# A change to a kernel

A Trainium2 kernel in raw Bass. Each change is traced through the code before it is run; then its result is given, and at the end why.

## The inputs

From the reference program:

~~~python
kernel_name = 'mk_early_fusion_embed_d2_tok_img768_r4_f2d255'
~~~

The reference program's inputs, by name, type and shape:

~~~text
x: float32 [4, 3, 512, 192]
x_txt: int32 [4, 128]
L0_tok_freq_bands: float32 [6]
L0_tok_W: float32 [192, 6912]
L0_txt_emb: float32 [8000, 192]
L0_txt_norm_w: float32 [2, 192]
L0_txt_in_proj_w: float32 [2, 192, 768]
L0_txt_conv_w: float32 [2, 384, 1, 4]
L0_txt_conv_b: float32 [2, 384]
L0_txt_x_proj_w: float32 [2, 384, 44]
L0_txt_dt_proj_w: float32 [2, 12, 384]
L0_txt_dt_proj_b: float32 [2, 384]
L0_txt_A_log: float32 [2, 384, 16]
L0_txt_D: float32 [2, 384]
L0_txt_out_proj_w: float32 [2, 384, 192]
L0_attn_w_qkv: float32 [576, 192]
L0_attn_b_qkv: float32 [576]
L0_attn_w_proj: float32 [192, 192]
L0_attn_b_proj: float32 [192]
L0_attn_projection: float32 [64, 16]
L0_ffn_Wqkv: float32 [192, 576]
L0_ffn_Wproj: float32 [192, 192]
L0_ffn_Wrouter: float32 [192, 8]
L0_ffn_W1: float32 [8, 192, 768]
L0_ffn_W2: float32 [8, 768, 192]
L0_ffn_ln1_g: float32 [192]
L0_ffn_ln1_b: float32 [192]
L0_ffn_ln2_g: float32 [192]
L0_ffn_ln2_b: float32 [192]
L1_attn_w_qkv: float32 [192, 576]
L1_attn_w_proj: float32 [192, 192]
L1_attn_b_proj: float32 [192]
L1_attn_fir_short_w: float32 [12, 16, 3]
L1_attn_fir_long_w: float32 [12, 16, 7]
L1_attn_mix: float32 [12, 12]
L1_attn_w_prune: float32 [192, 60]
L1_attn_b_prune: float32 [60]
L1_attn_w_g1: float32 [192, 192]
L1_attn_b_g1: float32 [192]
L1_attn_w_g2: float32 [192, 12]
L1_attn_b_g2: float32 [12]
L1_attn_w_id: float32 [192, 192]
L1_attn_id_static_logit: float32 [12]
L1_attn_w_idgate: float32 [192, 12]
L1_attn_b_idgate: float32 [12]
L1_ffn_gate_w: float32 [192, 8]
L1_ffn_gate_b: float32 [8]
L1_ffn_w1: float32 [8, 192, 768]
L1_ffn_b1: float32 [8, 768]
L1_ffn_w2: float32 [8, 768, 192]
L1_ffn_b2: float32 [8, 192]
~~~

## The kernel

This version passes the check below. Parts that the changes do not touch are left out, as marked.

~~~python
import math
from contextlib import ExitStack
import concourse.bass as bass
from concourse import mybir
F32 = mybir.dt.float32
I32 = mybir.dt.int32
ALU = mybir.AluOpType
ACT = mybir.ActivationFunctionType
AX = mybir.AxisListType
B = 4
NI = 512
NT = 128
N = NI + NT
P = 128
TB = N // P
TILES = B * TB
C = 192
CH = C // 2
H = 12
D = C // H
HALF = N // 2
EPS = 1e-5
ROUND = 1.5 * 2.0 ** 23
TWO_PI = 6.283185
class InOrder:
    def __init__(self, eng, own, per_turn=0):
        self.eng, self.own, self.per_turn, self.base, self.n = eng, own, per_turn, 0, 0
    def turn(self, i):
        self.base, self.n = i * self.per_turn, 0
    def step(self, ins):
        ins.then_inc(self.own, 1)
        self.n += 1
        self.eng.wait_ge(self.own, self.base + self.n)
    def announce(self, ins, sem, value):
        ins.then_inc(sem, 1)
        self.eng.wait_ge(sem, value)
    def count(self, ins):
        ins.then_inc(self.own, 1)
        self.n += 1
    def sem_step(self):
        self.eng.sem_inc(self.own, 1)
        self.n += 1
    def wait(self):
        self.eng.wait_ge(self.own, self.base + self.n)
    def ended(self):
        assert self.n == self.per_turn, (self.n, self.per_turn)
class Ring:
    def __init__(self, eng, banks, filled, taken, per_turn):
        self.eng, self.banks, self.filled, self.taken, self.per_turn = eng, banks, filled, taken, per_turn
        self.base, self.n = 0, 0
    def turn(self, i):
        assert self.n in (0, self.per_turn), (self.n, self.per_turn)
        self.base, self.n = i * self.per_turn, 0
    def bank(self):
        return self.banks[self.n % len(self.banks)]
    def free(self):
        self.eng.wait_ge(self.taken, self.base + self.n + 1)
        return self.bank()
    def fill(self, ins):
        ins.then_inc(self.filled, 1)
        self.n += 1
    def arrived(self, n=None):
        self.eng.wait_ge(self.taken, self.base + len(self.banks) + (self.n if n is None else n))
    def get(self):
        self.eng.wait_ge(self.filled, self.base + self.n + 1)
        return self.bank()
    def take(self, ins):
        ins.then_inc(self.taken, 1)
        self.n += 1
    def done(self):
        self.eng.wait_ge(self.taken, self.base + len(self.banks) + self.n)
    def ended(self):
        assert self.n == self.per_turn, (self.n, self.per_turn)
# ... lines 74 to 83 left out
    def sbuf(self, name, shape, dt=F32):
        return self.stack.enter_context(self.nc.sbuf_tensor(f"{self.stage}_{name}", shape, dt))
    def psum(self, name, shape, dt=F32):
        return self.stack.enter_context(self.nc.psum_tensor(f"{self.stage}_{name}", shape, dt))
# ... lines 88 to 90 left out
    def sems(self, *names):
        return [self.sem(n) for n in names]
# ... lines 93 to 102 left out
        turns = m.sbuf("turns", [P, 2, NI])
# ... lines 104 to 112 left out
        x_in = [x_in0, x_in1]
# ... lines 114 to 220 left out
def text_embedding(nc, h, ident, io):
    with Memory(nc, "txt") as m:
# ... lines 223 to 225 left out
        rows = m.sbuf("rows", [P, B], I32)
# ... lines 227 to 235 left out
        xn = m.sbuf("xn", [P, B, C])
# ... lines 237 to 254 left out
        bank = m.psum("bank", [P, 8, 512])
        XNT, XR, RES, XDB, DT, BN, CN, Y, OUT = 0, 2, 5, 0, 5, (0, 1), (5, 6), 2, 0
# ... lines 257 to 477 left out
        self.xn = m.sbuf(f"{name}_xn", [P, TB, C])
        self.xT = m.sbuf(f"{name}_xT", [CH, 2, N])
        self.var_ready = m.sem(f"{name}_var")
        self.rstd_ready = m.sem(f"{name}_rstd")
        self.xn_ready = m.sem(f"{name}_xn")
        self.psum_ready = m.sem(f"{name}_psum")
        self.xT_ready = m.sem(f"{name}_xT")
NORM_STEPS = 2 * TB + 2
def norm_rows(nc, dve, own, z, src, b, dst=None):
    dst = dst or (lambda s: z.xn[:, s, :])
# ... lines 488 to 502 left out
def transpose_rows(nc, pe, src, ident, bank, ready):
    for s in range(TB):
        for k in range(2):
            out = bank[0:CH, k, s * P:(s + 1) * P] if s < 4 else bank[0:CH, 2, k * P:(k + 1) * P]
            ins = nc.tensor.transpose(out, src(s, k), ident[:, :])
    ins.then_inc(ready, 1)
def copy_transposed(nc, bank, xT, ready, scale=None, shift=None):
    for k in range(2):
        for src, dst in ((bank[0:CH, k, :], xT[:, k, 0:4 * P]), (bank[0:CH, 2, k * P:(k + 1) * P], xT[:, k, 4 * P:])):
            if scale is None:
                ins = nc.scalar.activation(dst, src, ACT.Copy)
            else:
                ins = nc.scalar.activation(dst, src, ACT.Identity, scale=scale[:, k:k + 1], bias=shift[:, k:k + 1])
            ins.then_inc(ready, 1)
COPIES = 4
def load(sp, pairs, sem):
    for dst, src in pairs:
# ... lines 520 to 523 left out
GH = H // 2
# ... lines 525 to 538 left out
        ones = m.sbuf("ones", [1, P])
# ... lines 540 to 548 left out
        bank = m.psum("bank", [P, 8, 512])
        banks = (3, 4, 5, 6, 7)
        (loaded, set_up, filled, taken, attn_ready, aT_psum, aT_ready, h_ready, dve_own) = m.sems(
            *"loaded set_up filled taken attn_ready aT_psum aT_ready h_ready dve_own".split())
        pairs = ((w, io["perf_w"]), (bqk, io["perf_bqk"]), (bv, io["perf_bv"]), (wp, io["perf_wp"]), (bp, io["perf_bp"]),
                 (feat, io["perf_feat"]))
# ... lines 555 to 557 left out
            def _(sp):
                load(sp, pairs, loaded)
            @block.gpsimd
            def _(pool):
                nc.gpsimd.memset(v[:, :, :, :], 1.0).then_inc(set_up, 1)
                nc.gpsimd.memset(ctx[:, :, :], 0.0).then_inc(set_up, 1)
                nc.gpsimd.memset(ones[:, :], 1.0).then_inc(set_up, 1)
# ... lines 565 to 612 left out
            def _(act):
                with act.Fori(0, B) as b:
                    root(nc, act, z, b)
                    act.wait_ge(z.psum_ready, b + 1)
                    copy_transposed(nc, bank, z.xT, z.xT_ready)
                    act.wait_ge(aT_psum, b + 1)
                    copy_transposed(nc, bank, aT, aT_ready)
# ... lines 620 to 677 left out
PARTS = 3
# ... lines 679 to 681 left out
LOT = 4
# ... lines 683 to 695 left out
        ln = m.sbuf("ln", [CH, 2, 2])
        parts = m.sbuf("parts", [CH, 2, 2, PARTS, N], BF16)
        rest = m.sbuf("rest", [CH, HALF])
        bank = m.psum("bank", [P, 8, 512])
        banks = (3, 4, 5, 6, 7)
        (loaded, set_up, filled, taken, stored, dve_own) = m.sems(*"loaded set_up filled taken stored dve_own".split())
        pairs = ((wqk, io["att_wqk"]), (wv, io["att_wv"]), (ln, io["att_ln"]))
# ... lines 703 to 714 left out
            def _(pool):
                nc.gpsimd.memset(v[:, :, :, :], 1.0).then_inc(set_up, 1)
# ... lines 717 to 747 left out
            def _(act):
                act.wait_ge(loaded, LOADED)
                with act.Fori(0, B) as b:
                    root(nc, act, z0, b)
                    root(nc, act, z, b)
                    act.wait_ge(z.psum_ready, b + 1)
                    copy_transposed(nc, bank, z.xT, z.xT_ready, ln[:, 0, :], ln[:, 1, :])
# ... lines 755 to 782 left out
def softmax_attention(nc, x1, v, qk_rows, ident, io):
    with Memory(nc, "att") as m:
# ... lines 785 to 796 left out
        bank = m.psum("bank", [P, 8, 512])
        exp_banks, banks = (0, 2), (4, 6)
        (loaded, set_up, filled, taken, exp_filled, exp_taken, placed_ready, v_ready, lot_used, ones_ready, dve_own) = m.sems(
            *"loaded set_up filled taken exp_filled exp_taken placed_ready v_ready lot_used ones_ready dve_own".split())
        lot_in = m.sems(*(f"lot_in{i}" for i in range(LOTS)))
        LOT_IN = 16 * 2 * len(STACK)
        def two(slot, rows=P):
# ... lines 804 to 806 left out
        with nc.Block() as block:
# ... lines 808 to 819 left out
            def _(pool):
                nc.gpsimd.memset(k[ROWS:ALL_ROWS, :, :], 1.0).then_inc(ones_ready, 1)
                pool.wait_ge(ones_ready, 1)
                nc.gpsimd.memset(placed[:, :, :, :], 0.0).then_inc(set_up, 1)
            @block.vector
            def _(dve):
# ... lines 826 to 846 left out
                with dve.Fori(0, B) as b:
# ... lines 848 to 858 left out
                    for s in range(TB):
                        slot = ring.get()
                        row = x1[:, b * TB + s, :]
# ... lines 862 to 887 left out
            def _(pe):
# ... lines 889 to 893 left out
                pe.wait_ge(set_up, 2)
# ... lines 895 to 921 left out
                with pe.Fori(0, B) as b:
# ... lines 923 to 925 left out
                    for i in range(H + PV_LAG):
# ... lines 927 to 937 left out
                        if i >= PV_LAG:
# ... lines 939 to 941 left out
                            if head % LOT == LOT - 1:
                                pe.wait_ge(filled, ring.base + ring.n)
# ... lines 944 to 952 left out
                    for s in range(TB):
# ... lines 954 to 956 left out
                        ring.fill(ins)
                    ring.ended()
                    exps.ended()
def items_before(i):
    return sum((1 <= j <= H) + TB * (MAX_LAG <= j < H + MAX_LAG) for j in range(i)) + (1 <= i <= H)
# ... lines 962 to 1144 stand in the diff
STREAMS = 2 * B
PATHS = 5
SIDE = C + H + H * PATHS
SHORT, LONG = 3, 7
PAD = LONG - 1
MIX_ITEMS = 4 + TB + TB + 4 + TB + TB + 1
def mix_paths(nc, h, part, delta_weight, kq, k_rows, v_rows, ident, io):
    with Memory(nc, "mix") as m:
# ... lines 1153 to 1166 left out
        ones = m.sbuf("ones", [1, P])
# ... lines 1168 to 1175 left out
        hidden = m.sbuf("hidden", [CH, 2, N])
        top = m.sbuf("top", [P, TB, H])
        weights = m.sbuf("weights", [P, TB, H, PATHS])
        total = m.sbuf("total", [P, TB, H])
# ... lines 1180 to 1183 left out
        bank = m.psum("bank", [P, 8, 512])
        act_banks, banks = (0, 1, 2), (3, 4, 5, 6, 7)
        (loaded, set_up, mixer_ready, static_ready, filled, taken, act_filled, act_taken, norm2_ready, norm_ready, unit_ready,
         side_ready, dyn_ready, gap_ready, exp_ready, fir_ready, gate_raw, gate_ready, rows_stored, part_ready,
         dve_own) = m.sems(*(
             "loaded set_up mixer_ready static_ready filled taken act_filled act_taken norm2_ready norm_ready unit_ready "
             "side_ready dyn_ready gap_ready exp_ready fir_ready gate_raw gate_ready rows_stored part_ready dve_own").split())
        pairs = ((wq, io["mix_wq"]), (wkv, io["mix_wkv"]), (wside, io["mix_wside"]), (bside, io["mix_bside"]), (wg1, io["mix_wg1"]),
# ... lines 1192 to 1198 left out
        def weight(p):
            return weights[:, :, :, p]
        with nc.Block() as block:
            @block.sync
            def _(sp):
                load(sp, pairs, loaded)
                with sp.Fori(0, B) as b:
                    sp.wait_ge(unit_ready, b + 1)
                    sp.wait_ge(taken, b * MIX_ITEMS + len(banks) + 4 + TB)
                    for dram, buf in ((k_rows, unit[:, :, :]), (v_rows, kv[:, :, C:])):
                        sp.dma_start(dram[bass.ds(b * N, N), :].rearrange("(s p) c -> p s c", p=P), buf).then_inc(rows_stored, 16)
                sp.wait_ge(rows_stored, 32 * B + 32)
            @block.gpsimd
            def _(pool):
                pool.sem_inc(rows_stored, 32)
                nc.gpsimd.memset(vT[:, :, 0:PAD], 0.0).then_inc(set_up, 1)
                nc.gpsimd.memset(ones[:, :], 1.0).then_inc(set_up, 1)
            @block.vector
            def _(dve):
# ... lines 1218 to 1227 left out
                with dve.Fori(0, B) as b:
# ... lines 1229 to 1253 left out
                    logits = side[:, :, C + H:].rearrange("p s (h q) -> p s h q", q=PATHS)
# ... lines 1255 to 1262 left out
                    for half in range(2):
                        for which, first, n_taps in ((0, 0, SHORT), (1, SHORT, LONG)):
                            dst = fir[:, which, half, :]
                            for k in range(n_taps):
                                at = PAD - (n_taps - 1) + k
                                src, tap = vT[:, half, at:at + N], taps[:, half, first + k:first + k + 1]
# ... lines 1269 to 1398 left out
        bank = m.psum("bank", [CB, 2, 512])
        (block_ready, block_free, filled, taken, stored, a_in, zeroed, solved, back, dve_own) = m.sems(
            *"block_ready block_free filled taken stored a_in zeroed solved back dve_own".split())
# ... lines 1402 to 1470 left out
        update = m.sbuf("update", [CB, STREAMS, CK])
        K_T, T_T, Q_T, R_T, K = range(5)
        blocks = [m.sbuf(f"block{i}", [CB, 2, STREAMS, GH, CK]) for i in range(5)]
        bank = m.psum("bank", [CB, 8, 512])
# ... lines 1475 to 1580 left out
def project_paths(nc, h, part, delta_weight, o_rows, ident, io):
    with Memory(nc, "proj") as m:
# ... lines 1583 to 1587 left out
        ones = m.sbuf("ones", [1, P])
        bank = m.psum("bank", [P, 8, 512])
        banks = (3, 4, 5, 6, 7)
        (loaded, set_up, scaled, context_ready, cT_psum, cT_ready, filled, taken) = m.sems(
            *"loaded set_up scaled context_ready cT_psum cT_ready filled taken".split())
        pairs = ((wp, io["proj_w"]), (bp, io["proj_b"]))
        LOADED = 16 * (len(pairs) + B)
        with nc.Block() as block:
            @block.sync
            def _(sp):
                load(sp, pairs, loaded)
                for b in range(B):
                    sp.dma_start(delta[:, b * TB:(b + 1) * TB, :],
                                 o_rows[b * N:(b + 1) * N, :].rearrange("(s p) c -> p s c", p=P)).then_inc(loaded, 16)
            @block.gpsimd
            def _(pool):
                nc.gpsimd.memset(ones[:, :], 1.0).then_inc(set_up, 1)
            @block.vector
            def _(dve):
# ... lines 1607 to 1609 left out
                with dve.Fori(0, B) as b:
                    ring.turn(b)
                    here = bass.ds(b * TB, TB)
# ... lines 1613 to 1618 left out
                    for s in range(TB):
                        slot = ring.get()
                        row = h[:, b * TB + s, :]
# ... lines 1622 to 1624 left out
            def _(act):
                with act.Fori(0, B) as b:
                    act.wait_ge(cT_psum, b + 1)
                    copy_transposed(nc, bank, cT, cT_ready)
            @block.tensor
            def _(pe):
                ring = Ring(pe, banks, filled, taken, TB)
                pe.wait_ge(loaded, LOADED)
                pe.wait_ge(set_up, 1)
                with pe.Fori(0, B) as b:
# ... lines 1635 to 1637 left out
                    pe.wait_ge(cT_ready, b * COPIES + COPIES)
# ... lines 1639 to 1644 left out
def delta_attention(nc, h, part, ident, io):
    scratch = {k: nc.dram_tensor(k, (B * N, C), F32, kind="Internal").ap() for k in ("k_rows", "v_rows", "o_rows")}
    systems = {k: nc.dram_tensor(k, (GH * STREAMS * NC * CK, CK), F32, kind="Internal").ap() for k in ("g_rows", "t_rows")}
    with Memory(nc, "l1") as m:
        delta_weight = m.sbuf("delta_weight", [P, TILES, H])
        kq = m.sbuf("kq", [CH, 2, B, NC, 2 * CK])
        mask = m.sbuf("mask", [CB, GH])
        upto = m.sbuf("upto", [CB, CK])
        masks_in = m.sem("masks_in")
        with nc.Block() as block:
            @block.sync
            def _(sp):
                sp.wait_ge(masks_in, load(sp, ((mask, io["head_mask"]), (upto, io["upto"])), masks_in))
# ... lines 1658 to 1665 left out
def store(nc, h, out):
    with Memory(nc, "store") as m:
        stored = m.sem("stored")
        with nc.Block() as block:
            @block.sync
            def _(sp):
                rows = out.rearrange("b (s p) c -> p (b s) c", p=P)
                for b in range(B):
                    sp.dma_start(rows[:, b * TB:(b + 1) * TB, :], h[:, b * TB:(b + 1) * TB, :]).then_inc(stored, 16)
                sp.wait_ge(stored, 16 * B)
def program(nc, io, out):
    with Memory(nc, "all") as m:
        h = m.sbuf("h", [P, TILES, C])
        ident = m.sbuf("ident", [P, P])
        ident_in = m.sem("ident_in")
        with nc.Block() as block:
            @block.sync
            def _(sp):
                sp.dma_start(ident[:, :], io["ident"]).then_inc(ident_in, 16)
                sp.wait_ge(ident_in, 16)
        image_embedding(nc, h, io)
        text_embedding(nc, h, ident, io)
        performer(nc, h, ident, io)
        x1 = m.sbuf("x1", [P, TILES, C])
        with Memory(nc, "values") as n:
            v = n.sbuf("v", [P, TILES, H, DV])
            qk_rows = nc.dram_tensor("qk_rows", (B * 2 * PARTS, C, N), BF16, kind="Internal").ap()
            attention_operands(nc, h, x1, v, qk_rows, ident, io)
            softmax_attention(nc, x1, v, qk_rows, ident, io)
        experts(nc, h, x1, ident, io, True)
        delta_attention(nc, h, x1, ident, io)
        experts(nc, h, x1, ident, io, False)
        store(nc, h, out)
def layouts(i, np):
    a = {}
    flat = i["x"].reshape(B, NI, 3 * C).transpose(0, 2, 1)
    a["x"] = np.concatenate([flat[:, :512].reshape(B, 4, P, NI),
                             np.concatenate([flat[:, 512:], flat[:, 512:]], 1)[:, None]], 1).reshape(B * JC, P, NI)
    wt = i["L0_tok_W"].T.reshape(3 * C, 2 * BANDS, C)
    main = wt[:512].reshape(4, P, 2 * BANDS, C).transpose(1, 0, 2, 3).reshape(P, 8 * BANDS, C)
    last = np.concatenate([wt[512:, :BANDS], wt[512:, BANDS:]], 0)
# ... lines 1707 to 1734 left out
    bias = i["L0_attn_b_qkv"].reshape(3, 2, CH)
    a["perf_bqk"] = bias[0:2].transpose(2, 1, 0)
    a["perf_bv"] = i["L0_attn_b_qkv"][None, 2 * C:]
    a["perf_wp"] = halves(i["L0_attn_w_proj"].T)
    a["perf_bp"] = i["L0_attn_b_proj"][None]
    a["perf_feat"] = blocks(i["L0_attn_projection"])
    qkv = i["L0_ffn_Wqkv"].reshape(C, 3, H, D)
    a["att_wqk"] = halves(i["L0_ffn_Wqkv"][:, :2 * C])
# ... lines 1743 to 1748 stand in the diff
    a["moe_w1"] = halves(i["L0_ffn_W1"])
    a["moe_w2"] = i["L0_ffn_W2"].reshape(E, FFT, P, C).swapaxes(1, 2)
# ... lines 1751 to 1757 stand in the diff
    a["mix_wq"] = halves(w[:, :C])
    a["mix_wkv"] = halves(w[:, C:])
    a["mix_wside"] = halves(np.concatenate([i["L1_attn_w_id"], i["L1_attn_w_idgate"], i["L1_attn_w_prune"]], 1))
    a["mix_bside"] = np.concatenate([np.zeros(C, np.float32), i["L1_attn_b_idgate"], i["L1_attn_b_prune"]])[None]
    a["mix_wg1"] = halves(i["L1_attn_w_g1"])
    a["mix_bg1"] = vector(i["L1_attn_b_g1"])
# ... lines 1764 to 1775 left out
def kernel(**inputs):
# ... lines 1777 to 1781 left out
    io = {k: nc.dram_tensor(f"in_{k}", v.shape, mybir.dt.from_np(v.dtype), kind="ExternalInput").ap()
# ... lines 1783 to 1787 left out
~~~

## The check

Each version is built for the chip and then run in the instruction-level simulator with its race detector on. The run must end, and the outputs must be finite and agree with the reference within bounds. A version can fail by a data race, a semaphore race, a deadlock, NaN or inf, wrong values, a read of memory that it has not written, or a refusal by the build. The simulator fills memory that was never written with NaN and refuses most reads of bytes that still belong to an earlier tile.

## Change 1, to the kernel above

~~~diff
--- before.py
+++ after.py
@@ -962,183 +962,369 @@
 E = 8
 FF = 4 * C
 FFT = FF // P
-HIDDEN_ITEMS = E * 2 * FFT
-def experts(nc, h, x1, ident, io, top2):
-    name = "moe" if top2 else "ffn"
-    src = x1 if top2 else h
-    with Memory(nc, name) as m:
+WIDE = FF // 2
+def slots_for(k):
+    n = k * TILES + E - 1
+    return n + n % 2
+def route_tokens(nc, name, k, src, xn, where, share, table, x_rows, ident, ln, io):
+    slots = slots_for(k)
+    with Memory(nc, f"{name}_route") as m:
         z = Normed(m, "ln")
-        w1 = m.sbuf("w1", [CH, E, 2, FF])
-        w2 = m.sbuf("w2", [P, E, FFT, C])
         wr = m.sbuf("wr", [CH, 2, E])
+        br = m.sbuf("br", [1, E])
+        ones = m.sbuf("ones", [P, P])
+        earlier = m.sbuf("earlier", [P, P])
         before = m.sbuf("before", [P, E, E])
-        ln = m.sbuf("ln_gb", [CH, 2, 2])
-        b1 = m.sbuf("b1", [P, E, FFT])
-        b2 = m.sbuf("b2", [1, E, C])
-        br = m.sbuf("br", [1, E])
-        ones = m.sbuf("ones", [1, P])
-        hidden = m.sbuf("hidden", [P, 2, FFT, N])
-        logits = m.sbuf("logits", [P, TB, E])
-        above = m.sbuf("above", [P, TB, E, E])
-        ties = m.sbuf("ties", [P, TB, E, E])
-        rank = m.sbuf("rank", [P, TB, E])
-        first = m.sbuf("first", [P, TB, E])
-        second = m.sbuf("second", [P, TB, E])
-        best = m.sbuf("best", [P, 2, TB])
-        share = m.sbuf("share", [P, TB])
-        weight = m.sbuf("weight", [P, TB, E])
-        acc = m.sbuf("acc", [P, TB, C])
+        slot_no = m.sbuf("slot_no", [1, slots])
+        zeros = m.sbuf("zeros", [P, C])
+        logits = m.sbuf("logits", [P, TILES, E])
+        above = m.sbuf("above", [P, TILES, E, E])
+        ties = m.sbuf("ties", [P, TILES, E, E])
+        rank = m.sbuf("rank", [P, TILES, E])
+        chosen = m.sbuf("chosen", [P, k, TILES, E])
+        either = m.sbuf("either", [P, TILES, E])
+        best = m.sbuf("best", [P, 2, TILES])
+        ahead = m.sbuf("ahead", [P, TILES + 1, E])
+        used = m.sbuf("used", [P, E])
+        first_slot = m.sbuf("first_slot", [P, E + 1])
+        row = m.sbuf("row", [P, TILES, E])
+        picked = m.sbuf("picked", [P, k, TILES, E])
+        row_f = m.sbuf("row_f", [P, k, TILES])
+        passed = m.sbuf("passed", [1, slots, E])
+        expert_f = m.sbuf("expert_f", [1, slots + 2])
         bank = m.psum("bank", [P, 8, 512])
-        act_banks, banks = (0, 1, 2, 3), (4, 5, 6, 7)
-        ITEMS = 1 + E * TB
-        STEPS = NORM_STEPS + (16 if top2 else 4)
-        (loaded, weights_in, set_up, filled, taken, act_filled, act_taken, gap_ready, share_ready, h_ready, dve_own) = m.sems(
-            *"loaded weights_in set_up filled taken act_filled act_taken gap_ready share_ready h_ready dve_own".split())
-        pairs = ((wr, io[f"{name}_wr"]), (before, io["before"]))
-        pairs += ((ln, io["moe_ln"]),) if top2 else ((b1, io["ffn_b1"]), (b2, io["ffn_b2"]), (br, io["ffn_br"]))
+        LOGITS, EARLIER, TOTAL = 3, 4, 5
+        (loaded, set_up, zero_ready, zero_filled, logits_psum, logits_ready, gap_ready, exp_ready, chosen_ready, counted, where_ready,
+         kept, pool_own, scattered, dve_own, router_step) = m.sems(*(
+             "loaded set_up zero_ready zero_filled logits_psum logits_ready gap_ready exp_ready chosen_ready counted where_ready kept pool_own scattered "
+             "dve_own router_step").split())
+        pairs = ((wr, io[f"{name}_wr"]), (before, io["before"]), (earlier, io["earlier"]), (slot_no, io["slot_no"][:, 0:slots]))
+        if k == 1:
+            pairs += ((br, io["ffn_br"]),)
         LOADED = 16 * len(pairs)
         def other(ap):
-            return ap.unsqueeze(2).to_broadcast([P, TB, E, E])
+            return ap.unsqueeze(2).to_broadcast([P, TILES, E, E])
         def this(ap):
-            return ap.unsqueeze(3).to_broadcast([P, TB, E, E])
+            return ap.unsqueeze(3).to_broadcast([P, TILES, E, E])
         with nc.Block() as block:
             @block.sync
             def _(sp):
                 load(sp, pairs, loaded)
-                for e in range(E):
-                    sp.dma_start(w1[:, e, :, :], io[f"{name}_w1"][e]).then_inc(weights_in, 16)
-                    sp.dma_start(w2[:, e, :, :], io[f"{name}_w2"][e]).then_inc(weights_in, 16)
+                sp.wait_ge(zero_ready, 1)
+                sp.dma_start(x_rows.rearrange("(s p) c -> p s c", p=P), zeros[:, :].unsqueeze(1).to_broadcast([P, slots, C])).then_inc(zero_filled, 16)
             @block.gpsimd
             def _(pool):
+                nc.gpsimd.memset(zeros[:, :], 0.0).then_inc(zero_ready, 1)
                 nc.gpsimd.memset(ones[:, :], 1.0).then_inc(set_up, 1)
+                pool.sem_inc(kept, 1)
+                with pool.Fori(0, B) as b:
+                    pool.wait_ge(z.xn_ready, b * TB + TB)
+                    pool.sem_inc(pool_own, 1)
+                    nc.gpsimd.tensor_copy(xn[:, bass.ds(b * TB, TB), :], z.xn[:, :, :]).then_inc(kept, 1)
+                pool.wait_ge(kept, B + 1)
+                pool.wait_ge(zero_filled, 16)
+                pool.wait_ge(where_ready, 1)
+                pool.sem_inc(pool_own, 1)
+                for j in range(k):
+                    for t in range(TILES):
+                        nc.gpsimd.indirect_dma_start(out=x_rows, out_offset=bass.IndirectOffsetOnAxis(ap=where[:, j, t:t + 1], axis=0),
+                                                     in_=xn[:, t, :], in_offset=None).then_inc(scattered, 16)
+                pool.wait_ge(scattered, 16 * k * TILES)
             @block.vector
             def _(dve):
-                own = InOrder(dve, dve_own, STEPS)
-                ring = Ring(dve, banks, filled, taken, ITEMS)
-                dve.sem_inc(taken, len(banks))
-                dve.sem_inc(h_ready, 1)
+                own = InOrder(dve, dve_own, NORM_STEPS + 1)
+                dve.sem_inc(logits_ready, 1)
                 dve.wait_ge(loaded, LOADED)
                 with dve.Fori(0, B) as b:
                     own.turn(b)
-                    ring.turn(b)
-                    dve.wait_ge(h_ready, b * TB + 1)
+                    here = bass.ds(b * TB, TB)
+                    dve.wait_ge(kept, b + 1)
+                    own.sem_step()
                     norm_rows(nc, dve, own, z, lambda s: src[:, b * TB + s, :], b)
-                    slot = ring.get()
-                    ring.take(nc.vector.tensor_copy(logits[:, :, :], bank[:, slot, 0:TB * E].rearrange("p (s e) -> p s e", s=TB)))
-                    ring.done()
-                    own.count(nc.vector.tensor_tensor(above[:, :, :, :], other(logits[:, :, :]), this(logits[:, :, :]), ALU.is_gt))
-                    own.step(nc.vector.tensor_tensor(ties[:, :, :, :], other(logits[:, :, :]), this(logits[:, :, :]), ALU.is_equal))
-                    own.step(nc.vector.tensor_tensor(ties[:, :, :, :], ties[:, :, :, :],
-                                                     before[:, :, :].unsqueeze(1).to_broadcast([P, TB, E, E]), ALU.mult))
-                    own.step(nc.vector.tensor_tensor(above[:, :, :, :], above[:, :, :, :], ties[:, :, :, :], ALU.add))
-                    own_rank = nc.vector.tensor_reduce(rank[:, :, :], above[:, :, :, :], AX.X, ALU.add)
-                    if top2:
-                        own.step(own_rank)
-                        own.count(nc.vector.tensor_scalar(first[:, :, :], rank[:, :, :], 0.0, None, ALU.is_equal))
-                        own.step(nc.vector.tensor_scalar(second[:, :, :], rank[:, :, :], 1.0, None, ALU.is_equal))
-                        own.count(nc.vector.tensor_reduce(best[:, 0, :], logits[:, :, :], AX.X, ALU.max))
-                        own.step(nc.vector.tensor_tensor(weight[:, :, :], logits[:, :, :], second[:, :, :], ALU.mult))
-                        own.step(nc.vector.tensor_reduce(best[:, 1, :], weight[:, :, :], AX.X, ALU.add))
-                        nc.vector.tensor_tensor(share[:, :], best[:, 1, :], best[:, 0, :], ALU.subtract).then_inc(gap_ready, 1)
-                        dve.wait_ge(share_ready, b + 1)
-                        own.step(nc.vector.tensor_scalar(best[:, 0, :], share[:, :], 1.0, None, ALU.add))
-                        own.step(nc.vector.reciprocal(best[:, 0, :], best[:, 0, :]))
-                        own.step(nc.vector.tensor_tensor(best[:, 1, :], best[:, 0, :], share[:, :], ALU.mult))
-                        own.count(nc.vector.tensor_tensor(first[:, :, :], first[:, :, :], best[:, 0, :].unsqueeze(2).to_broadcast([P, TB, E]), ALU.mult))
-                        own.step(nc.vector.tensor_tensor(second[:, :, :], second[:, :, :], best[:, 1, :].unsqueeze(2).to_broadcast([P, TB, E]), ALU.mult))
-                        own.step(nc.vector.tensor_tensor(weight[:, :, :], first[:, :, :], second[:, :, :], ALU.add))
-                        base = lambda s: x1[:, b * TB + s, :]
-                    else:
-                        own_rank.then_inc(gap_ready, 1)
-                        dve.wait_ge(gap_ready, b + 1)
-                        nc.vector.tensor_scalar(weight[:, :, :], rank[:, :, :], 0.0, None, ALU.is_equal).then_inc(share_ready, 1)
-                        dve.wait_ge(share_ready, b + 1)
-                    for e in range(E):
-                        for s in range(TB):
-                            slot = ring.get()
-                            if e == 0:
-                                start = x1[:, b * TB + s, :] if top2 else h[:, b * TB + s, :]
-                            else:
-                                start = acc[:, s, :]
-                                dve.wait_ge(taken, ring.base + len(banks) + ring.n - TB + 1)
-                            ring.take(nc.vector.scalar_tensor_tensor(acc[:, s, :], bank[:, slot, 0:C], weight[:, s, e:e + 1], start,
-                                                                     ALU.mult, ALU.add))
-                    ring.done()
-                    for s in range(TB):
-                        row = h[:, b * TB + s, :]
-                        if top2:
-                            ins = nc.vector.tensor_tensor(row, row, acc[:, s, :], ALU.add)
-                        else:
-                            ins = nc.vector.tensor_scalar(row, acc[:, s, :], 1.0, None, ALU.mult)
-                        ins.then_inc(h_ready, 1)
-                    ring.ended()
+                    dve.wait_ge(logits_psum, b + 1)
+                    nc.vector.tensor_scalar(logits[:, here, :], bank[:, LOGITS, 0:TB * E].rearrange("p (s e) -> p s e", s=TB),
+                                            1.0, None, ALU.mult).then_inc(logits_ready, 1)
                     own.ended()
+                step = InOrder(dve, router_step)
+                dve.wait_ge(logits_ready, B + 1)
+                step.count(nc.vector.tensor_tensor(above[:, :, :, :], other(logits[:, :, :]), this(logits[:, :, :]), ALU.is_gt))
+                step.step(nc.vector.tensor_tensor(ties[:, :, :, :], other(logits[:, :, :]), this(logits[:, :, :]), ALU.is_equal))
+                step.step(nc.vector.tensor_tensor(ties[:, :, :, :], ties[:, :, :, :],
+                                                  before[:, :, :].unsqueeze(1).to_broadcast([P, TILES, E, E]), ALU.mult))
+                step.step(nc.vector.tensor_tensor(above[:, :, :, :], above[:, :, :, :], ties[:, :, :, :], ALU.add))
+                step.step(nc.vector.tensor_reduce(rank[:, :, :], above[:, :, :, :], AX.X, ALU.add))
+                for j in range(k):
+                    step.count(nc.vector.tensor_scalar(chosen[:, j, :, :], rank[:, :, :], float(j), None, ALU.is_equal))
+                step.wait()
+                if k == 2:
+                    nc.vector.tensor_tensor(either[:, :, :], chosen[:, 0, :, :], chosen[:, 1, :, :], ALU.add).then_inc(chosen_ready, 1)
+                    step.count(nc.vector.tensor_reduce(best[:, 0, :], logits[:, :, :], AX.X, ALU.max))
+                    step.step(nc.vector.tensor_tensor(row[:, :, :], logits[:, :, :], chosen[:, 1, :, :], ALU.mult))
+                    step.step(nc.vector.tensor_reduce(best[:, 1, :], row[:, :, :], AX.X, ALU.add))
+                    nc.vector.tensor_tensor(share[:, 1, :], best[:, 1, :], best[:, 0, :], ALU.subtract).then_inc(gap_ready, 1)
+                    dve.wait_ge(exp_ready, 1)
+                    step.step(nc.vector.tensor_scalar(share[:, 0, :], share[:, 1, :], 1.0, None, ALU.add))
+                    step.step(nc.vector.reciprocal(share[:, 0, :], share[:, 0, :]))
+                    step.count(nc.vector.tensor_tensor(share[:, 1, :], share[:, 0, :], share[:, 1, :], ALU.mult))
+                else:
+                    nc.vector.tensor_copy(either[:, :, :], chosen[:, 0, :, :]).then_inc(chosen_ready, 1)
+                step.step(nc.vector.memset(ahead[:, 0, :], 0.0))
+                dve.wait_ge(counted, 1)
+                total = bank[:, TOTAL, 0:TILES * E].rearrange("p (t e) -> p t e", t=TILES)
+                for t in range(TILES):
+                    step.step(nc.vector.tensor_tensor(ahead[:, t + 1, :], ahead[:, t, :], total[:, t, :], ALU.add))
+                step.step(nc.vector.tensor_scalar(used[:, :], ahead[:, TILES, :], (P - 1) / 2, 1.0 / P, ALU.add, ALU.mult))
+                step.step(nc.vector.tensor_scalar(used[:, :], used[:, :], ROUND, None, ALU.add))
+                step.step(nc.vector.tensor_scalar(used[:, :], used[:, :], ROUND, None, ALU.subtract))
+                step.step(nc.vector.memset(first_slot[:, 0:1], 0.0))
+                for e in range(E):
+                    step.step(nc.vector.tensor_tensor(first_slot[:, e + 1:e + 2], first_slot[:, e:e + 1], used[:, e:e + 1], ALU.add))
+                step.step(nc.vector.tensor_scalar(used[:, :], first_slot[:, 0:E], float(P), None, ALU.mult))
+                step.step(nc.vector.tensor_tensor(row[:, :, :], bank[:, EARLIER, 0:TILES * E].rearrange("p (t e) -> p t e", t=TILES),
+                                                  ahead[:, 0:TILES, :], ALU.add))
+                step.step(nc.vector.tensor_tensor(row[:, :, :], row[:, :, :], used[:, :].unsqueeze(1).to_broadcast([P, TILES, E]), ALU.add))
+                step.step(nc.vector.tensor_tensor(picked[:, :, :, :], chosen[:, :, :, :],
+                                                  row[:, :, :].unsqueeze(1).to_broadcast([P, k, TILES, E]), ALU.mult))
+                step.step(nc.vector.tensor_reduce(row_f[:, :, :], picked[:, :, :, :], AX.X, ALU.add))
+                nc.vector.tensor_copy(where[:, :, :], row_f[:, :, :]).then_inc(where_ready, 1)
+                step.count(nc.vector.memset(expert_f[:, :], 0.0))
+                step.step(nc.vector.tensor_tensor(passed[:, :, :], first_slot[0:1, 1:E + 1].unsqueeze(1).to_broadcast([1, slots, E]),
+                                                  slot_no[:, :].unsqueeze(2).to_broadcast([1, slots, E]), ALU.is_le))
+                step.step(nc.vector.tensor_reduce(expert_f[:, 2:], passed[:, :, :], AX.X, ALU.add))
+                step.step(nc.vector.tensor_scalar(expert_f[:, :], expert_f[:, :], float(E - 1), None, ALU.min))
+                step.step(nc.vector.tensor_copy(table[:, :], expert_f[:, :]))
             @block.scalar
             def _(act):
-                ring = Ring(act, act_banks, act_filled, act_taken, HIDDEN_ITEMS)
-                act.sem_inc(act_taken, len(act_banks))
                 act.wait_ge(loaded, LOADED)
                 with act.Fori(0, B) as b:
-                    ring.turn(b)
                     root(nc, act, z, b)
                     act.wait_ge(z.psum_ready, b + 1)
-                    copy_transposed(nc, bank, z.xT, z.xT_ready, *((ln[:, 0, :], ln[:, 1, :]) if top2 else ()))
-                    if top2:
-                        act.wait_ge(gap_ready, b + 1)
-                        nc.scalar.activation(share[:, :], share[:, :], ACT.Exp).then_inc(share_ready, 1)
-                    for e in range(E):
-                        for f in range(FFT):
-                            for c in range(2):
-                                slot = ring.get()
-                                dst = hidden[:, e % 2, f, c * HALF:(c + 1) * HALF]
-                                bias = {} if top2 else {"bias": b1[:, e, f:f + 1]}
-                                ring.take(nc.scalar.activation(dst, bank[:, slot, 0:HALF], ACT.Gelu, **bias))
-                    ring.ended()
+                    copy_transposed(nc, bank, z.xT, z.xT_ready, *((ln[:, 0, :], ln[:, 1, :]) if k == 2 else ()))
+                if k == 2:
+                    act.wait_ge(gap_ready, 1)
+                    nc.scalar.activation(share[:, 1, :], share[:, 1, :], ACT.Exp).then_inc(exp_ready, 1)
             @block.tensor
             def _(pe):
-                ring = Ring(pe, banks, filled, taken, ITEMS)
-                up = Ring(pe, act_banks, act_filled, act_taken, HIDDEN_ITEMS)
                 pe.wait_ge(loaded, LOADED)
                 pe.wait_ge(set_up, 1)
-                def widen(e):
+                with pe.Fori(0, B) as b:
+                    pe.wait_ge(z.xn_ready, b * TB + TB)
+                    transpose_rows(nc, pe, lambda s, c: z.xn[:, s, c * CH:(c + 1) * CH], ident, bank, z.psum_ready)
+                    pe.wait_ge(z.xT_ready, b * COPIES + COPIES)
+                    pe.wait_ge(logits_ready, b + 1)
+                    for s in range(TB):
+                        out = bank[:, LOGITS, s * E:(s + 1) * E]
+                        for c in range(2):
+                            ins = nc.tensor.matmul(out, z.xT[:, c, s * P:(s + 1) * P], wr[:, c, :], start=(c == 0), stop=(k == 2 and c == 1))
+                        if k == 1:
+                            ins = nc.tensor.matmul(out, ones[0:1, :], br[:, :], start=False, stop=True)
+                    ins.then_inc(logits_psum, 1)
+                pe.wait_ge(chosen_ready, 1)
+                mask = either[:, :, :].rearrange("p t e -> p (t e)")
+                nc.tensor.matmul(bank[:, EARLIER, 0:TILES * E], earlier[:, :], mask, start=True, stop=True)
+                nc.tensor.matmul(bank[:, TOTAL, 0:TILES * E], ones[:, :], mask, start=True, stop=True).then_inc(counted, 1)
+def always(d):
+    return True
+def run_slots(nc, name, k, table, x_rows, y_rows, w1, w2, b2, ones_row, weights_in, ident, ln):
+    slots = slots_for(k)
+    rows = CH if k == 2 else CH + 1
+    with Memory(nc, f"{name}_slots") as m:
+        x = m.sbuf("x", [P, 2, C])
+        xT = m.sbuf("xT", [CH + 1, 2, 2, P])
+        hidden = m.sbuf("hidden", [P, 2, FF])
+        hT = m.sbuf("hT", [P, 2, FFT, P])
+        y = m.sbuf("y", [P, 2, C])
+        bank = m.psum("bank", [P, 8, 512])
+        UP, HT, OUT, XT = (0, 2), 4, 6, 7
+        (ones_ready, xT_psum, xT_ready, up_psum, hidden_ready, hT_psum, hT_ready, y_psum, y_ready) = m.sems(
+            *"ones_ready xT_psum xT_ready up_psum hidden_ready hT_psum hT_ready y_psum y_ready".split())
+        x_in = m.sems("x_in0", "x_in1")
+        y_stored = m.sems("y_stored0", "y_stored1")
+        def by_slot(dram, i):
+            return dram[bass.ds(i * P, P), :]
+        def turns(eng, turn):
+            def pair(p):
+                for c in range(2):
+                    i = p * 2 + c
+                    turn(i, c, p, lambda d: 0 <= i + d < slots)
+            pair(0)
+            with eng.Fori(1, slots // 2 - 1) as p:
+                for c in range(2):
+                    turn(p * 2 + c, c, p, always)
+            pair(slots // 2 - 1)
+            pair(slots // 2)
+        with nc.Block() as block:
+            @block.sync
+            def _(sp):
+                def turn(i, c, p, exists):
+                    if exists(0) and exists(2):
+                        sp.wait_ge(xT_psum, i + 1)
+                        sp.dma_start(x[:, c, :], by_slot(x_rows, i + 2)).then_inc(x_in[c], 16)
+                    if exists(-2):
+                        sp.wait_ge(y_ready, i)
+                        sp.dma_start(by_slot(y_rows, i - 2), y[:, c, :]).then_inc(y_stored[c], 16)
+                for c in range(2):
+                    sp.dma_start(x[:, c, :], by_slot(x_rows, c)).then_inc(x_in[c], 16)
+                turns(sp, turn)
+                for c in range(2):
+                    sp.wait_ge(y_stored[c], 16 * (slots // 2) + 16)
+            @block.gpsimd
+            def _(pool):
+                nc.gpsimd.memset(xT[CH:CH + 1, :, :, :], 1.0).then_inc(ones_ready, 1)
+            @block.vector
+            def _(dve):
+                for c in range(2):
+                    dve.sem_inc(y_stored[c], 16)
+                dve.sem_inc(y_ready, 1)
+                def turn(i, c, p, exists):
+                    if exists(-1):
+                        dve.wait_ge(hT_psum, i)
+                        for at, n in ((0, 4), (4, FFT - 4)):
+                            nc.vector.tensor_copy(hT[:, 1 - c, at:at + n, :],
+                                                  bank[:, HT + at // 4, 0:n * P].rearrange("p (f t) -> p f t", t=P)).then_inc(hT_ready, 1)
+                    if exists(-2):
+                        dve.wait_ge(y_psum, i - 1)
+                        dve.wait_ge(y_stored[c], p * 16)
+                        nc.vector.tensor_copy(y[:, c, :], bank[:, OUT, 0:C]).then_inc(y_ready, 1)
+                turns(dve, turn)
+            @block.scalar
+            def _(act):
+                def rows_in(i, c):
+                    act.wait_ge(xT_psum, i + 1)
+                    for half in range(2):
+                        src, dst = bank[0:CH, XT, half * P:(half + 1) * P], xT[0:CH, c, half, :]
+                        if k == 2:
+                            ins = nc.scalar.activation(dst, src, ACT.Identity, scale=ln[:, 0, half:half + 1], bias=ln[:, 1, half:half + 1])
+                        else:
+                            ins = nc.scalar.activation(dst, src, ACT.Copy)
+                        ins.then_inc(xT_ready, 1)
+                def turn(i, c, p, exists):
+                    if exists(0):
+                        for part in range(2):
+                            act.wait_ge(up_psum, i * 2 + part + 1)
+                            nc.scalar.activation(hidden[:, c, part * WIDE:(part + 1) * WIDE], bank[:, UP[c] + part, 0:WIDE],
+                                                 ACT.Gelu).then_inc(hidden_ready, 1)
+                    if exists(1):
+                        rows_in(i + 1, 1 - c)
+                rows_in(0, 0)
+                turns(act, turn)
+            @block.tensor
+            def _(pe):
+                def transpose_x(i, c, p):
+                    pe.wait_ge(x_in[c], p * 16 + 16)
+                    for half in range(2):
+                        ins = nc.tensor.transpose(bank[0:CH, XT, half * P:(half + 1) * P], x[:, c, half * CH:(half + 1) * CH], ident[:, :])
+                    ins.then_inc(xT_psum, 1)
+                def widen(i, c, e):
+                    pe.wait_ge(xT_ready, i * 2 + 2)
+                    for part in range(2):
+                        for half in range(2):
+                            n = rows if half else CH
+                            weights = w1[0:n, bass.ds(e, 1), half, part * WIDE:(part + 1) * WIDE].rearrange("p o f -> p (o f)")
+                            ins = nc.tensor.matmul(bank[:, UP[c] + part, 0:WIDE], xT[0:n, c, half, :], weights, start=(half == 0), stop=(half == 1))
+                        ins.then_inc(up_psum, 1)
+                def transpose_hidden(c):
                     for f in range(FFT):
-                        for c in range(2):
-                            slot = up.free()
-                            for k in range(2):
-                                ins = nc.tensor.matmul(bank[:, slot, 0:HALF], w1[:, e, k, f * P:(f + 1) * P], z.xT[:, k, c * HALF:(c + 1) * HALF],
-                                                       start=(k == 0), stop=(k == 1))
-                            up.fill(ins)
-                with pe.Fori(0, B) as b:
-                    ring.turn(b)
-                    up.turn(b)
-                    pe.wait_ge(z.xn_ready, b * TB + TB)
-                    transpose_rows(nc, pe, lambda s, k: z.xn[:, s, k * CH:(k + 1) * CH], ident, bank, z.psum_ready)
-                    pe.wait_ge(z.xT_ready, b * COPIES + COPIES)
-                    slot = ring.free()
-                    for s in range(TB):
-                        for k in range(2):
-                            ins = nc.tensor.matmul(bank[:, slot, s * E:(s + 1) * E], z.xT[:, k, s * P:(s + 1) * P], wr[:, k, :], start=(k == 0),
-                                                   stop=(top2 and k == 1))
-                        if not top2:
-                            ins = nc.tensor.matmul(bank[:, slot, s * E:(s + 1) * E], ones[:, :], br[:, :], start=False, stop=True)
-                    ring.fill(ins)
-                    for e in range(E):
-                        if e == 0:
-                            pe.wait_ge(weights_in, 16 * 2 * E)
-                            widen(0)
-                        if e + 1 < E:
-                            widen(e + 1)
-                        up.arrived((e + 1) * 2 * FFT)
+                        ins = nc.tensor.transpose(bank[:, HT + f // 4, (f % 4) * P:(f % 4 + 1) * P], hidden[:, c, f * P:(f + 1) * P], ident[:, :])
+                    ins.then_inc(hT_psum, 1)
+                def narrow(c, e):
+                    for f in range(FFT):
+                        ins = nc.tensor.matmul(bank[:, OUT, 0:C], hT[:, c, f, :], w2[:, bass.ds(e, 1), f, :].rearrange("p o c -> p (o c)"),
+                                               start=(f == 0), stop=(k == 2 and f == FFT - 1))
+                    if k == 1:
+                        ins = nc.tensor.matmul(bank[:, OUT, 0:C], ones_row[:, :], b2[:, bass.ds(e, 1), :].rearrange("p o c -> p (o c)"),
+                                               start=False, stop=True)
+                    ins.then_inc(y_psum, 1)
+                experts = []
+                def turn(i, c, p, exists):
+                    if c == 0:
+                        n = 4 if exists(0) else 2
+                        entries = table[0:1, bass.ds(i, n)] if exists is always else table[0:1, i:i + n]
+                        _, experts[:] = nc.values_load_multi_w_load_instructions(entries, engines=[mybir.EngineType.PE], min_val=0, max_val=E - 1)
+                    if exists(0):
+                        widen(i, c, experts[2 + c])
+                        if exists(1):
+                            transpose_x(i + 1, 1 - c, p + c)
+                    if exists(-1):
+                        if exists(-2):
+                            pe.wait_ge(hT_ready, i * 2 - 2)
+                        pe.wait_ge(hidden_ready, i * 2)
+                        transpose_hidden(1 - c)
+                    if exists(-2):
+                        if not exists(-1):
+                            pe.wait_ge(hT_ready, i * 2 - 2)
+                        pe.wait_ge(y_ready, i - 1)
+                        narrow(c, experts[c])
+                pe.wait_ge(*weights_in)
+                pe.wait_ge(ones_ready, 1)
+                transpose_x(0, 0, 0)
+                turns(pe, turn)
+def combine(nc, name, k, h, x1, where, share, y_rows):
+    with Memory(nc, f"{name}_combine") as m:
+        found = m.sbuf("found", [P, B, k, TB, C])
+        base_ready, added = m.sems("base_ready", "added")
+        found_in = m.sems(*(f"found_in{b}" for b in range(B)))
+        with nc.Block() as block:
+            @block.gpsimd
+            def _(pool):
+                for b in range(B):
+                    for j in range(k):
                         for s in range(TB):
-                            slot = ring.free()
-                            for f in range(FFT):
-                                ins = nc.tensor.matmul(bank[:, slot, 0:C], hidden[:, e % 2, f, s * P:(s + 1) * P], w2[:, e, f, :], start=(f == 0),
-                                                       stop=(top2 and f == FFT - 1))
-                            if not top2:
-                                ins = nc.tensor.matmul(bank[:, slot, 0:C], ones[:, :], b2[:, e, :], start=False, stop=True)
-                            ring.fill(ins)
-                    ring.ended()
-                    up.ended()
+                            nc.gpsimd.indirect_dma_start(out=found[:, b, j, s, :], out_offset=None, in_=y_rows,
+                                                         in_offset=bass.IndirectOffsetOnAxis(ap=where[:, j, b * TB + s:b * TB + s + 1], axis=0),
+                                                         ).then_inc(found_in[b], 16)
+            @block.vector
+            def _(dve):
+                done = InOrder(dve, added)
+                for b in range(B):
+                    rows = h[:, b * TB:(b + 1) * TB, :]
+                    if k == 2:
+                        done.step(nc.vector.tensor_tensor(rows, rows, x1[:, b * TB:(b + 1) * TB, :], ALU.add))
+                    dve.wait_ge(found_in[b], 16 * k * TB)
+                    if k == 1:
+                        done.step(nc.vector.tensor_tensor(rows, rows, found[:, b, 0, :, :], ALU.add))
+                        continue
+                    for j in range(k):
+                        for s in range(TB):
+                            t = b * TB + s
+                            done.count(nc.vector.scalar_tensor_tensor(h[:, t, :], found[:, b, j, s, :], share[:, j, t:t + 1], h[:, t, :],
+                                                                      ALU.mult, ALU.add))
+                        done.wait()
+def experts(nc, h, x1, ident, io, top2):
+    name, k = ("moe", 2) if top2 else ("ffn", 1)
+    slots = slots_for(k)
+    x_rows, y_rows = (nc.dram_tensor(f"{name}_{r}_rows", (slots * P, C), F32, kind="Internal").ap() for r in ("x", "y"))
+    with Memory(nc, name) as m:
+        where = m.sbuf("where", [P, k, TILES], I32)
+        share = m.sbuf("share", [P, k, TILES])
+        table = m.sbuf("table", [1, slots + 2], I32)
+        w1 = m.sbuf("w1", [CH + 1, E, 2, FF])
+        w2 = m.sbuf("w2", [P, E, FFT, C])
+        b2 = m.sbuf("b2", [1, E, C])
+        ones_row = m.sbuf("ones_row", [1, P])
+        ln = m.sbuf("ln_gb", [CH, 2, 2])
+        weights_in, ones_set = m.sems("weights_in", "ones_set")
+        weights = [(w1[0:CH, e, :, :], io[f"{name}_w1"][e]) for e in range(E)] + [(w2[:, e, :, :], io[f"{name}_w2"][e]) for e in range(E)]
+        if k == 1:
+            weights += [(w1[CH:CH + 1, :, 1, :], io["ffn_b1"]), (b2[:, :, :], io["ffn_b2"])]
+        with nc.Block() as block:
+            @block.sync
+            def _(sp):
+                if k == 2:
+                    sp.dma_start(ln[:, :, :], io["moe_ln"]).then_inc(ones_set, 16)
+                    sp.wait_ge(ones_set, 16)
+            @block.scalar
+            def _(act):
+                for dst, src in weights:
+                    act.dma_start(dst, src).then_inc(weights_in, 16)
+            @block.vector
+            def _(dve):
+                nc.vector.memset(ones_row[:, :], 1.0)
+        with Memory(nc, f"{name}_rows") as n:
+            xn = n.sbuf("xn", [P, TILES, C])
+            route_tokens(nc, name, k, x1 if top2 else h, xn, where, share, table, x_rows, ident, ln, io)
+        run_slots(nc, name, k, table, x_rows, y_rows, w1, w2, b2, ones_row, (weights_in, 16 * len(weights)), ident, ln)
+        combine(nc, name, k, h, x1, where, share, y_rows)
 CK = 16
 NC = N // CK
 CB = GH * CK
@@ -1743,6 +1929,8 @@
     a["att_wv"] = halves(qkv[:, 2].reshape(C, C))
     a["att_wp"] = halves(i["L0_ffn_Wproj"])
     a["att_ln"] = np.stack([vector(i["L0_ffn_ln1_g"]), vector(i["L0_ffn_ln1_b"])], 1)
+    a["earlier"] = np.triu(np.ones((P, P), np.float32), 1)
+    a["slot_no"] = np.arange(slots_for(2), dtype=np.float32)[None]
     a["before"] = np.broadcast_to(np.tril(np.ones((E, E), np.float32), -1), (P, E, E))
     a["moe_ln"] = np.stack([vector(i["L0_ffn_ln2_g"]), vector(i["L0_ffn_ln2_b"])], 1)
     a["moe_wr"] = halves(i["L0_ffn_Wrouter"])
@@ -1751,7 +1939,7 @@
     a["ffn_wr"] = halves(i["L1_ffn_gate_w"])
     a["ffn_br"] = i["L1_ffn_gate_b"][None]
     a["ffn_w1"] = halves(i["L1_ffn_w1"])
-    a["ffn_b1"] = i["L1_ffn_b1"].reshape(E, FFT, P).transpose(2, 0, 1)
+    a["ffn_b1"] = i["L1_ffn_b1"][None]
     a["ffn_w2"] = i["L1_ffn_w2"].reshape(E, FFT, P, C).swapaxes(1, 2)
     a["ffn_b2"] = i["L1_ffn_b2"][None]
     w = i["L1_attn_w_qkv"]
~~~

### Trace

1. The diff by hunk.
   - Constants: `HIDDEN_ITEMS` goes; `WIDE = 384` and `slots_for` arrive (k=2: 40+7=47, made 48; k=1: 27, made 28).
   - `route_tokens`: logits for all 20 tiles, ranks, slot numbers, `where`, `table`, a zero fill of `x_rows`, and an indirect scatter. PSUM banks 0-2 transposes, 3 logits, 4 earlier, 5 total.
   - `run_slots`: a pipeline over slots with banks `(0, 2), 4, 6, 7`.
   - `combine`: an indirect gather and an add into `h`.
   - `experts`: allocates weights and calls the three.
   - Layouts: `earlier` and `slot_no` added; `ffn_b1` becomes [1, 8, 768].

2. Route loop. Is bank 3 overwritten before DVE reads it? `dve.sem_inc(logits_ready, 1)` gives 1. PE turn 0 waits 1, turn 1 waits 2 (the copy of turn 0), turn 3 waits 4. After the loop `dve.wait_ge(logits_ready, B + 1)` needs 5 = 1+4. Closed.

3. The old `h_ready` and ring waits left. Is `z.xn` rewritten too early? In turn b+1 DVE has passed `logits_psum` at b+1, so PE's transposes are done. It also waits `kept` at b+2, which is the initial 1 plus pool copies 0..b. `xT` is rewritten only after `psum_ready` of the next turn, behind PE's earlier matmuls, which complete in program order. Closed. `own` counts `NORM_STEPS + 1`; the old block counted exactly 16 beyond `NORM_STEPS` for `top2` and 4 otherwise, so `norm_rows` supplies `NORM_STEPS` and `sem_step` the one.

4. Accumulation in bank 3: each 8-column group starts with `start=(c == 0)`, which clears the bank's bits. The Trainium skill's PSUM page says bits are cleared, not data, so a finished group survives; each group ends before the next starts. `br` follows with `start=False` in its own group. Sound.

5. Router arithmetic. `earlier` is strictly upper, so `earlier[k,p]=1` for k<p, and the matmul gives the count of earlier partitions; `ones` gives totals on every partition. `counted` rides the second matmul. `used`: count 0 gives 63.5/128=0.496, rounded 0; 1 gives 0.504, 1; 128 gives 1.496, 1; 129 gives 1.504, 2. The two `ROUND` instructions are separate and stepped. The sum of used slots is at most 47, below 48. `row` adds one PSUM input to SBUF, which is legal for VectorE.

6. Same-engine read-after-write: does each reader follow a wait? `chosen` is counted and then `step.wait()`; `best` and `row` are stepped; `share[:, 1]` crosses to ACT by `gap_ready` and back by `exp_ready`; the last product is counted and the `ahead` memset's step waits for it. `expert_f` memset is counted, and the `passed` step waits for both. `table` entries 0 and 1 are zero and the rest are at most 7. Closed.

7. Scatter. `zeros` is written before `zero_ready`; the fill posts 16 to `zero_filled`; pool waits that, `where_ready` and `kept` at 5, then issues 40 (or 20) DMAs and waits 640 (or 320). Could two hit one row? Rows within an expert are ranks, and experts own disjoint slots, so all indices differ. The shared semaphore `scattered` is waited only at its full total. `x_rows` is fully written by the zero fill.

8. `run_slots`, x side. Preloads fill slots 0 and 1. At i=0 SP waits `xT_psum` 1, then loads slot 2. PE `transpose_x(2, 0, 1)` waits `x_in[0]` at 32: preload plus one load. The loop ends at i=slots-3, so i+2=slots-1 exists. Bank 7 is reused only after `widen` waits `xT_ready` at 2i+2. Holds.

9. Hidden side. `widen(i)` reuses `UP[c]` from slot i-2; PE in turn i-1 waited `hidden_ready` at 2i-2, which covers slots 0..i-2. ACT writes `hidden[c]` for slot i after `up_psum`, behind PE's transposes of slot i-2 in turn i-1. Bank 4-5 reuse: `hT_ready` at 2i-2 covers slot i-2. DVE overwrites `hT[1 - c]` after `hT_psum` at i, issued behind `narrow` of slot i-3. Closed.

10. y side. `y_ready` starts at 1. Turn 2: PE waits 1, `narrow` slot 0, DVE waits `y_psum` 1 and `y_stored[0]` 16 (the initial increment), then `y_ready` is 2, and SP's wait of 2 is met. At p=2 DVE waits 32, one finished store. Last, i=48: PE waits `y_ready` 47; i=49 takes the `not exists(-1)` branch with `hT_ready` at 96 = 2*48. SP ends at 16*24+16. Deadlock? SP's load of slot i+1 precedes its turn i-1 store wait, and that wait looks only backwards. None.

11. Table registers. At even i entries i..i+3 are slots i-2..i+1, so `experts[2 + c]` is slot i+c and `experts[c]` slot i+c-2. At i=48 n=2 reads 48..49 of 50. In bounds. Whether the load helper's register use fits is in no printed line.

12. Unwritten bytes? For k=1 `w1[0:97]` is read only at half 1, where `ffn_b1` lands and `xT` row 96 is 1.0, with `ones_ready` waited. For k=2 `rows = 96`. Row 96 starts a quadrant. `weights_in` is 256 or 288. `ones_row` has no semaphore; its block ends first, the same order that lets `store` read DVE's unsignalled last `h` writes in the passing code. `y_rows` is written for all slots, empty ones included, and Gelu of those is finite.

13. `combine`: `found_in[b]` reaches 160 or 80, matching 16·k·TB. For k=2, h + x1 + shares; for k=1, h + the expert's row. Both equal the old result. `done.wait()` separates j=0 from j=1 on the same rows.

14. Space: `h`, `x1` and `ident` 31 KiB, weights about 93 KiB, route under 50 KiB: far below the limit. `WIDE` of 384 fp32 fits one bank.

15. Weighing: no fault follows from a printed line. The riskiest new access is the 40 unordered scatters into `x_rows`, closed by the distinct rows of step 7 and `pool.wait_ge(scattered, 16 * k * TILES)`. The remaining doubt is the treatment of indirect DMAs and of register loads by the builder. The forecast is that it passes.

Verdict before the run: it passes the check (chance of passing: 78 in 100).

### Result

The version passed the check.

## Why change 1 passed

A near version failed with a semaphore race:

~~~text
SemaphoreRace: Pool (I-6070) increments semaphore 109:moe_route_set_up from 1 to 2 and is not ordered after PE (I-6437)'s wait for it >= 1, which can be met by Pool (I-6058) (incremented it to 1) and also by this update: on hardware the wait may pass after either.
~~~

From that version to this one:

~~~diff
--- before.py
+++ after.py
@@ -996,6 +996,6 @@
         LOGITS, EARLIER, TOTAL = 3, 4, 5
         (loaded, set_up, zero_ready, zero_filled, logits_psum, logits_ready, gap_ready, exp_ready, chosen_ready, counted, where_ready,
-         kept, scattered, dve_own, router_step) = m.sems(*(
-             "loaded set_up zero_ready zero_filled logits_psum logits_ready gap_ready exp_ready chosen_ready counted where_ready kept scattered "
+         kept, pool_own, scattered, dve_own, router_step) = m.sems(*(
+             "loaded set_up zero_ready zero_filled logits_psum logits_ready gap_ready exp_ready chosen_ready counted where_ready kept pool_own scattered "
              "dve_own router_step").split())
         pairs = ((wr, io[f"{name}_wr"]), (before, io["before"]), (earlier, io["earlier"]), (slot_no, io["slot_no"][:, 0:slots]))
@@ -1020,10 +1020,10 @@
                 with pool.Fori(0, B) as b:
                     pool.wait_ge(z.xn_ready, b * TB + TB)
-                    pool.sem_inc(set_up, 1)
+                    pool.sem_inc(pool_own, 1)
                     nc.gpsimd.tensor_copy(xn[:, bass.ds(b * TB, TB), :], z.xn[:, :, :]).then_inc(kept, 1)
                 pool.wait_ge(kept, B + 1)
                 pool.wait_ge(zero_filled, 16)
                 pool.wait_ge(where_ready, 1)
-                pool.sem_inc(set_up, 1)
+                pool.sem_inc(pool_own, 1)
                 for j in range(k):
                     for t in range(TILES):
@@ -1880,4 +1880,6 @@
             softmax_attention(nc, x1, v, qk_rows, ident, io)
         experts(nc, h, x1, ident, io, True)
+        delta_attention(nc, h, x1, ident, io)
+        experts(nc, h, x1, ident, io, False)
         store(nc, h, out)
 def layouts(i, np):
~~~

In `route_tokens`, PE issues `pe.wait_ge(set_up, 1)` before matmuls that read `ones`. Pool supplies the increment with `nc.gpsimd.memset(ones[:, :], 1.0).then_inc(set_up, 1)`. That wait is unambiguous only if every other increment of `set_up` is ordered after it or after the increment it counts.

Pool later does bookkeeping increments, one in each of the four loop turns and one before the scatter. In this version both are `pool.sem_inc(pool_own, 1)`, and no printed line waits on `pool_own`, so `set_up` has one increment.

The near version wrote `pool.sem_inc(set_up, 1)` in both places. The first follows `pool.wait_ge(z.xn_ready, b * TB + TB)`. By the printed lines `z.xn` comes from DVE's `norm_rows`, and in the first loop turn nothing on that path shows PE past its wait. The message says so: Pool I-6070 moves `moe_route_set_up` from 1 to 2 and is not ordered after PE I-6437's wait for at least 1, which Pool I-6058 can also meet. I-6058 is likely the memset and I-6070 likely the loop's first `sem_inc`.

The deciding rule is the one behind the message: an increment that could also meet a wait must be ordered after it or after the increments it counts. The PSUM page separately says a sequencer-only increment does not signal completion, so that `sem_inc` was no proof that `ones` had landed. A chip run of either version is not run.

The trace in hindsight. No step decided it: `set_up` in `route_tokens` and `pool_own` were never traced, so the pass was forecast without closing the near version's risk. Steps 2, 3 and 7 do recount the other handshakes correctly: `logits_ready` 5, `kept` 5, `scattered` 640 or 320.

Step 12 is false in "DVE's unsignalled last `h` writes": the earlier code ends them with `ins.then_inc(h_ready, 1)`, though `store` does not wait for it. Step 6 is false in "`best` and `row` are stepped" for `best[:, 0, :]`, which is counted; the step on `row` waits for it. Step 14's "weights about 93 KiB" is off: the tiles of `experts` come to 93,208 bytes, about 91 KiB, which does not change its conclusion.

The unseen body of `norm_rows` underlies step 3. The pass settles the doubts of steps 11 and 15 about register loads and indirect DMAs.

To carry over. When a change adds bookkeeping `sem_inc` calls to an engine, list every incrementer of each semaphore another engine waits on, and check that each later increment is ordered after that wait, or after the increments it counts, or goes to a semaphore of its own.
